# A change to a kernel

A Trainium2 kernel in Tile for eight cores. Each change is traced through the code before it is run; then its result is given, and at the end why.

## The inputs

From the reference program:

~~~python
kernel_name = 'mk_hybrid_d1_jaxref_r8_6f90a3'
~~~

The reference program's inputs, by name, type and shape, before any split over the cores:

~~~text
L0_attn_a_x: bfloat16 [4, 1024, 128]
L0_attn_a_w_attn: bfloat16 [256, 128]
L0_attn_a_b_attn: bfloat16 [256]
L0_attn_a_w_k2: bfloat16 [128, 128]
L0_attn_a_b_k2: bfloat16 [128]
L0_attn_a_w_proj: bfloat16 [128, 128]
L0_attn_a_b_proj: bfloat16 [128]
L0_attn_b_W_in: bfloat16 [128, 512]
L0_attn_b_conv_w: bfloat16 [256, 1, 4]
L0_attn_b_conv_b: bfloat16 [256]
L0_attn_b_W_x: bfloat16 [256, 96]
L0_attn_b_W_dt: bfloat16 [64, 256]
L0_attn_b_b_dt: bfloat16 [256]
L0_attn_b_A_log: bfloat16 [256, 16]
L0_attn_b_D: bfloat16 [256]
L0_attn_b_W_out: bfloat16 [256, 128]
L0_ffn_sw1: bfloat16 [128, 256]
L0_ffn_sw2: bfloat16 [128, 256]
L0_ffn_sw3: bfloat16 [256, 128]
L0_ffn_ew1: bfloat16 [8, 128, 256]
L0_ffn_ew2: bfloat16 [8, 128, 256]
L0_ffn_ew3: bfloat16 [8, 256, 128]
L0_ffn_rw: bfloat16 [128, 8]
L0_ffn_rb: bfloat16 [8]
~~~

## The kernel

This version passes the check below. Parts that the changes do not touch are left out, as marked.

~~~python
import contextlib
import numpy as np
from concourse import mybir, bass
from concourse.libnrt import PhysicalAddress
from concourse.kernels.custom_comms.operand import DstId, remote_transfer
from concourse.kernels.custom_comms.subchip_allgather import plan
# ... lines 7 to 13 stand in the diff
SC = 8.0 ** -0.5
def input_shard_spec():
    return {
        "L0_attn_a_x": (("core_a", "core_b"), None, None),
        "L0_attn_a_w_k2": ("hbm", None),
        "L0_attn_a_b_k2": ("hbm",),
        "L0_attn_b_W_dt": (None, "hbm"),
        "L0_attn_b_b_dt": ("hbm",),
        "L0_attn_b_A_log": ("hbm", None),
        "L0_attn_b_D": ("hbm",),
    }
class K:
    pass
def kernel(tc, ins, outs):
    nc = tc.nc
    V, S, G, PE = nc.vector, nc.scalar, nc.gpsimd, nc.tensor
    i_ = lambda n: ins["L0_" + n]
    k = K()
    with contextlib.ExitStack() as st:
        P = st.enter_context(tc.sbuf_pool(name="sb", bufs=1))
        PS = st.enter_context(tc.psum_pool(name="ps", bufs=1))
        DR = st.enter_context(tc.tile_pool(name="dr", bufs=1, space=bass.MemoryType.DRAM))
        def sb(name, shape, dt=HF, bufs=1):
# ... lines 37 to 53 stand in the diff
                k.table = "exp"
        def silu_table():
# ... lines 56 to 66 stand in the diff
        def send(slot, src_of, dst_of):
            for arm in tc.SwitchCoreId([mybir.EngineType.Pool], n=128):
                me = plan(2, 0)[arm.pa.phys]
                tr = []
                for d, w in enumerate(me.writes):
                    pa = PhysicalAddress.from_phys(w.dst)
                    tr.append(remote_transfer(
                        dst_ids=[DstId(rid=pa.rid, pnc=pa.pnc)], dma_engine_mask=w.engines,
                        remote_sem=cc.sems[slot].sem, src=src_of(d), dst=dst_of(me.rank)))
                cc.remote_dma_fused(tr)
        pid = nc.sync.partition_id()
# ... lines 78 to 80 left out
        ra = pida % 2
        nra = 1 - ra
        table = np.zeros((128, 128 + 128 + 128 + 8 + 256 + 9), np.float32)
        ii = np.arange(128)
        table[:, 0:128] = np.eye(128)
        for a in range(128):
            for b in range(128):
                if a // 32 == b // 32 and a % 32 < 8 and b % 32 < 8:
                    table[a, 128 + b] = 1.0
                if a < b:
                    table[a, 256 + b] = 1.0
        table[:, 384:392] = np.arange(8)[None]
        for f in range(64):
            h, i = f // 8, f % 8
            table[f, 392 + (h // 4) * 128 + 32 * (h % 4) + i] = 1.0
        table[8::32, 648] = 1.0
        for f in range(64):
            table[f, 649 + f // 8] = 1.0
# ... lines 99 to 102 left out
        tabd = nc.inline_tensor(table, name="tabd")
        vsd = nc.inline_tensor(vs, name="vsd")
        xt = sb("xt", [128, 8, D], BF)
        xv = i_("attn_a_x")[0, :, :].rearrange("(n p) d -> p n d", p=128)
        nc.sync.dma_start(out=xt[:, 0:4, :], in_=xv[:, 0:4, :])
        tab = sb("tab", [128, 657], F32)
        nc.scalar.dma_start(out=tab[:], in_=tabd[:, :])
        wnat = sb("wnat", [64, 3, D], BF)
        wa = i_("attn_a_w_attn")
        nc.sync.dma_start(out=wnat[:, 0, :], in_=wa[bass.ds(r * 64, 64), :])
        nc.sync.dma_start(out=wnat[:, 1, :], in_=wa[bass.ds(r * 64 + 128, 64), :])
        nc.scalar.dma_start(out=wnat[:, 2, :], in_=i_("attn_a_w_k2")[:, :])
        bnat = sb("bnat", [64, 3], BF)
        ba = i_("attn_a_b_attn").rearrange("(a b) -> a b", b=1)
        nc.sync.dma_start(out=bnat[:, 0:1], in_=ba[bass.ds(r * 64, 64), :])
        nc.sync.dma_start(out=bnat[:, 1:2], in_=ba[bass.ds(r * 64 + 128, 64), :])
        nc.scalar.dma_start(out=bnat[:, 2:3], in_=i_("attn_a_b_k2").rearrange("(a b) -> a b", b=1)[:, :])
# ... lines 120 to 128 stand in the diff
        nc.sync.dma_start(out=bpr[:], in_=i_("attn_a_b_proj").rearrange("(a b) -> a b", a=1)[:, :])
        w1 = sb("w1", [128, 9, 256], BF)
        w2 = sb("w2", [128, 9, 256], BF)
        w3 = sb("w3", [128, 9, 2, D], BF)
        rw = sb("rw", [128, 8], BF)
        rb = sb("rb", [1, 8], BF)
        nc.sync.dma_start(out=rw[:], in_=i_("ffn_rw")[:, :])
        nc.sync.dma_start(out=rb[:], in_=i_("ffn_rb").rearrange("(a b) -> a b", a=1)[:, :])
        nc.sync.dma_start(out=w1[:, 8, :], in_=i_("ffn_sw1")[:, :])
        nc.sync.dma_start(out=w2[:, 8, :], in_=i_("ffn_sw2")[:, :])
        nc.sync.dma_start(out=w3[:, 8], in_=i_("ffn_sw3")[:, :].rearrange("(a p) d -> p a d", p=128))
        nc.sync.dma_start(out=w1[:, 0:8, :], in_=i_("ffn_ew1")[:, :, :].rearrange("e p h -> p e h"))
        nc.sync.dma_start(out=w2[:, 0:8, :], in_=i_("ffn_ew2")[:, :, :].rearrange("e p h -> p e h"))
        for a in range(2):
            nc.sync.dma_start(out=w3[:, 0:8, a, :], in_=i_("ffn_ew3")[:, a * 128:(a + 1) * 128, :].rearrange("e p d -> p e d"))
        winx = sb("winx", [128, 2, D], BF)
        winz = sb("winz", [128, D], BF)
        cwb = sb("cwb", [128, 2, D, 4], BF)
        cb = sb("cb", [128, 2], BF)
        wx = sb("wx", [128, 2, 96], BF)
        wdt = sb("wdt", [64, D], BF)
        bdt = sb("bdt", [1, D], BF)
        alog = sb("alog", [128, 16], BF)
        dcol = sb("dcol", [128, 1], BF)
        wo = sb("wo", [128, 2, D], BF)
# ... lines 154 to 156 left out
        for o, rr in enumerate((r, nr)):
            nc.sync.dma_start(out=winx[:, o, :], in_=win[:, bass.ds(rr * 128, 128)])
            nc.sync.dma_start(out=cwb[:, o], in_=cw[:, bass.ds(rr * 128, 128), :].to_broadcast([128, 128, 4]))
            nc.sync.dma_start(out=cb[:, o:o + 1], in_=cbd[bass.ds(rr * 128, 128), :])
            nc.sync.dma_start(out=wx[:, o, :], in_=i_("attn_b_W_x")[bass.ds(rr * 128, 128), :])
        nc.sync.dma_start(out=winz[:], in_=win[:, bass.ds(r * 128 + 256, 128)])
        nc.sync.dma_start(out=wdt[:], in_=i_("attn_b_W_dt")[:, :])
        nc.sync.dma_start(out=bdt[:], in_=i_("attn_b_b_dt").rearrange("(a b) -> a b", a=1)[:, :])
        nc.sync.dma_start(out=alog[:], in_=i_("attn_b_A_log")[:, :])
        nc.sync.dma_start(out=dcol[:], in_=i_("attn_b_D").rearrange("(a b) -> a b", b=1)[:, :])
        nc.sync.dma_start(out=wo[:], in_=i_("attn_b_W_out")[:, :].rearrange("(a p) d -> p a d", p=128))
        idf = tab[:, 0:128]
        blockm = tab[:, 128:256]
        strict = tab[:, 256:384]
        row8 = tab[:, 648:649]
        headsel = tab[0:64, 649:657]
        iota8 = tab[:, 384:392]
        idb = sb("idb", [128, 128], BF)
        idh = sb("idh", [128, 128])
        selb = sb("selb", [64, 256], BF)
        vselh = sb("vselh", [128, 64])
        ones = sb("ones", [1, 512])
        G.memset(ones[:], 1.0)
        nhalf = sb("nhalf", [128, 8], F32)
        G.memset(nhalf[:], -0.5)
        V.tensor_copy(idh[:], idf)
        V.tensor_copy(idb[:], idf)
# ... lines 184 to 190 stand in the diff
            for t in range(n):
                V.bn_stats(stt[:, t, :], xin[:, t, :])
                V.bn_aggr(mv[:, t, :], stt[:, t, :])
            G.tensor_scalar(ve[:, 0:n], mv[:, 0:n, 1], 1e-5, None, op0=O.add)
            G.tensor_tensor(ve[:, 0:n], ve[:, 0:n], nhalf[:, 0:n], op=O.pow)
# ... lines 196 to 207 stand in the diff
        V.tensor_scalar(bcol[:, :, 1], bcol[:, :, 1], row8, None, op0=O.add)
        bt = sb("bt", [128, 2], F32)
        V.tensor_scalar(bt[:], bcol[:, :, 2], 0.01 * SC, None, op0=O.mult)
        xn = sb("xn", [128, 8, D])
        xnT = sb("xnT", [128, T + 1])
        qT = sb("qT", [128, 2, T])
        kT = sb("kT", [128, 2, T])
        qaT = sb("qaT", [128, 2, T])
        kaT = sb("kaT", [128, 2, T])
        katok = sb("katok", [128, 8, 256])
        vaug = sb("vaug", [128, 8, 8, 32])
        vsh = sb("vsh", [128, 8, 64])
        yar = sb("yar", [128, 8, 8, 32])
        eau = sb("eau", [128, 8, 8, 32])
# ... lines 222 to 258 stand in the diff
            n = len(ts)
# ... lines 260 to 266 stand in the diff
                V.tensor_copy(katok[:, 4 * hf:4 * hf + 4, g * 128:(g + 1) * 128], ps[:, 0:512].rearrange("p (t f) -> p t f", t=4))
        class Attn:
# ... lines 269 to 280 stand in the diff
                self.i += 1
                off, segs = 0, []
                for kb, dq in pk:
                    segs.append((kb, dq, off, L - 128 * dq))
# ... lines 285 to 291 stand in the diff
                            j = 2 * jp + jj
                            rows = slice(32 * j, 32 * j + 9)
                            PE.matmul(s_[:, jj, o:o + w], lhsT=kT[rows, g, kb * 128:kb * 128 + 128],
                                      rhs=qT[rows, g, c * L + 128 * dq:c * L + L], start=True, stop=True, tile_position=(32 * j, 0))
                    S.activation(pt[:, :, 0:off], s_[:, :, 0:off], A.Exp, scale=SC)
                    for kb, dq, o, w in segs:
                        if kb >= self.kb0:
                            G.affine_select(out=pt[:, :, o:o + 128], in_=pt[:, :, o:o + 128], pattern=[[0, 2], [1, 128]],
                                            compare_op=O.is_ge, fill=0.0, base=0, channel_multiplier=-1)
                    pts.append(pt)
# ... lines 302 to 317 stand in the diff
                    if self.i < len(self.work):
# ... lines 319 to 371 stand in the diff
                        if k.S is not None:
                            PE.matmul(so, lhsT=idh[:], rhs=k.S[:, g, :], start=False, stop=(g == 1))
# ... lines 374 to 380 stand in the diff
                    for j in range(4):
# ... lines 382 to 487 stand in the diff
        dd = sb("dd", [128, 128])
        dcf = sb("dcf", [128, 1], F32)
        k.h = None
        def late_consts():
# ... lines 492 to 498 stand in the diff
            bpr2 = sb("bpr2", [1, D], F32)
            G.tensor_scalar(bpr2[:], bpr[:], 2.0, None, op0=O.mult)
            G.tensor_copy(bprh[:], bpr2[:])
            G.memset(xm[0][:, 0:3], 0.0)
            S.activation(na[:], alog[:], A.Exp)
            G.tensor_scalar(na[:], na[:], -1.0, None, op0=O.mult)
            for o in range(2):
                for q in range(4):
                    G.tensor_tensor(wk[:, o, q, :], winx[:, o, :], cwb[:, o, :, q], op=O.mult)
            G.tensor_copy(cbf[:], cb[:])
# ... lines 509 to 668 stand in the diff
~~~

## The check

Each version is built for the chip and then run in the instruction-level simulator with its race detector on. The run must end, and the outputs must be finite and agree with the reference within bounds. A version can fail by a data race, a semaphore race, a deadlock, NaN or inf, wrong values, a read of memory that it has not written, or a refusal by the build. The simulator fills memory that was never written with NaN and refuses most reads of bytes that still belong to an earlier tile. Tile gives a tile its slot at its first write; tiles of one tag take their slots in the order in which the code first writes them, while other ready work may be reordered; a deadlock over slots is found when the kernel is built.

## Change 1, to the kernel above

~~~diff
--- before.py
+++ after.py
@@ -7,7 +7,7 @@
 A = mybir.ActivationFunctionType
 O = mybir.AluOpType
 BF, HF, F32, U32 = mybir.dt.bfloat16, mybir.dt.float16, mybir.dt.float32, mybir.dt.uint32
-T, D, NCH = 1024, 128, 2
+T, D, NCH = 1024, 128, 4
 L = T // NCH
 LO = L // 2
 NT, NO = L // 128, LO // 128
@@ -37,17 +37,8 @@
             return P.tile(shape, dt, tag=name, name=name, bufs=bufs)
         def pt_(tag, bufs, shape=None, dt=F32):
             return PS.tile(shape or [128, 512], dt, tag=tag, name=tag, bufs=bufs)
-        def sc():
-            return pt_("sc", 2, [128, 2, 512])
-        def pv():
-            return pt_("pv", 1)
-        def ab(c, dt=F32):
-            if c:
-                return pt_("sc", 2, [128, 2, 512] if dt == F32 else [128, 2, 1024], dt)[:, 0, :]
+        def ab(dt=F32):
             return pt_("ab", 2, [128, 512] if dt == F32 else [128, 1024], dt)
-        mm = ab
-        def acc(c):
-            return pv() if c else pt_("acc", 1)
         def exp_table():
             if k.table != "exp":
                 S.preload_act_table_set("natural_log_exp_and_others")
@@ -56,11 +47,11 @@
             if k.table != "silu":
                 S.preload_act_table_set("silu_and_others")
                 k.table = "silu"
-        k.table = None
+        k.table = "exp"
         yfull = [sb(f"yfull{c}", [128, 2, 2, LO]) for c in range(NCH)]
         xm = [sb(f"xm{c}", [128, 3 + L]) for c in range(NCH)]
         yrec = [sb(f"yrec{c}", [128, 2, LO]) for c in range(NCH)]
-        every = [sb(f"every{c}", [128, 8, NO * D], BF) for c in range(NCH)]
+        every = [sb(f"every{c}", [128, 8, D], BF) for c in range(NCH)]
         cc = st.enter_context(tc.collective(
             replica_groups=[list(range(8))],
             shared_outs=[t[:] for t in yfull + xm + yrec + every], sems=4 * NCH))
@@ -120,9 +111,9 @@
         vsel32 = sb("vsel32", [128, 64], F32)
         nc.scalar.dma_start(out=vsel32[:], in_=vsd[bass.ds(ra * 128, 128), :])
         nc.sync.dma_start(out=xt[:, 4:8, :], in_=xv[:, 4:8, :])
-        xo = sb("xo", [128, NCH, NO, D], BF)
+        xo = sb("xo", [128, NCH, D], BF)
         for c in range(NCH):
-            nc.scalar.dma_start(out=xo[:, c], in_=i_("attn_a_x")[0, bass.ds(ra * LO + c * L, LO), :].rearrange("(n p) d -> p n d", p=128))
+            nc.scalar.dma_start(out=xo[:, c], in_=i_("attn_a_x")[0, bass.ds(ra * LO + c * L, LO), :])
         wpn = sb("wpn", [128, D], BF)
         nc.sync.dma_start(out=wpn[:], in_=i_("attn_a_w_proj")[:, :])
         bpr = sb("bpr", [1, D], BF)
@@ -184,7 +175,7 @@
         V.tensor_copy(selb[:], tab[0:64, 392:648])
         V.tensor_copy(vselh[:], vsel32[:])
         S.preload_act_table_set("exp_and_others")
-        def layernorm(xin, n, xout, name):
+        def layernorm(xin, n, xout):
             stt = sb("stt", [128, 8, 6], F32, 2)
             mv = sb("mv", [128, 8, 2], F32, 2)
             ve = sb("ve", [128, 8], F32, 2)
@@ -196,12 +187,13 @@
             for t in range(n):
                 V.tensor_scalar(xout[:, t, :], xin[:, t, :], mv[:, t, 0:1], ve[:, t:t + 1], op0=O.subtract, op1=O.mult)
         wpad = sb("wpad", [128, 3, 256], BF)
+        ps = pt_("sc", 2, [128, 2, 512])
         for m in range(3):
-            ps = ab(0)
-            PE.matmul(ps[:, 0:256], lhsT=wnat[:, m, :], rhs=selb[:], start=True, stop=True)
-            S.copy(wpad[:, m, :], ps[:, 0:256])
+            PE.matmul(ps[:, m // 2, (m % 2) * 256:(m % 2) * 256 + 256], lhsT=wnat[:, m, :], rhs=selb[:], start=True, stop=True)
+        S.copy(wpad[:, 0:2, :].rearrange("p a b -> p (a b)"), ps[:, 0, :])
+        S.copy(wpad[:, 2, :], ps[:, 1, 0:256])
         bcol = sb("bcol", [128, 2, 3], F32)
-        ps = mm(0)
+        ps = ab()
         for g in range(2):
             PE.matmul(ps[:, 3 * g:3 * g + 3], lhsT=selb[:, g * 128:(g + 1) * 128], rhs=bnat[:], start=(g == 0), stop=(g == 1))
         V.tensor_copy(bcol[:], ps[:, 0:6].rearrange("p (g m) -> p g m", g=2))
@@ -222,37 +214,37 @@
         k.S = None
         def xnorm(hf):
             tl = slice(4 * hf, 4 * hf + 4)
-            layernorm(xt[:, tl], 4, xn[:, tl], "a")
-            ps = mm(hf, HF)
+            layernorm(xt[:, tl], 4, xn[:, tl])
+            ps = ab(HF)
             for t in range(4):
                 PE.transpose(ps[:, t * 128:(t + 1) * 128], xn[:, 4 * hf + t, :], idh[:])
             V.tensor_copy(xnT[:, hf * 512:(hf + 1) * 512], ps[:, 0:512])
         def qkv(hf):
             cs = slice(hf * 512, hf * 512 + 512)
-            ps = mm(0)
+            for g in range(2):
+                gs = slice(g * 128, g * 128 + 128)
+                p1 = ab()
+                PE.matmul(p1[:], lhsT=wpad[:, 0, gs], rhs=xnT[:, cs], start=True, stop=True)
+                V.tensor_scalar(qT[:, g, cs], p1[:], bcol[:, g, 0:1], None, op0=O.add)
+                p1 = ab()
+                PE.matmul(p1[:], lhsT=wpad[:, 1, gs], rhs=xnT[:, cs], start=True, stop=True)
+                S.activation(kT[:, g, cs], p1[:], A.Identity, bias=bcol[:, g, 1:2])
+        def vproj(hf):
+            ps = ab()
             for t in range(4):
                 PE.matmul(ps[:, t * 64:(t + 1) * 64], lhsT=xnT[:, hf * 512 + t * 128:hf * 512 + t * 128 + 128], rhs=vselh[:], start=(t == 0), stop=(t == 3))
-            for g in range(2):
-                gs = slice(g * 128, g * 128 + 128)
-                p1 = ab(0)
-                PE.matmul(p1[:], lhsT=wpad[:, 0, gs], rhs=xnT[:, cs], start=True, stop=True)
-                V.tensor_scalar(qT[:, g, cs], p1[:], bcol[:, g, 0:1], None, op0=O.add)
-                p1 = ab(0)
-                PE.matmul(p1[:], lhsT=wpad[:, 1, gs], rhs=xnT[:, cs], start=True, stop=True)
-                S.activation(kT[:, g, cs], p1[:], A.Identity, bias=bcol[:, g, 1:2])
-                if g == 0:
-                    V.tensor_copy(vaug[:, 4 * hf:4 * hf + 4, :, 0:8], ps[:, 0:256].rearrange("p (t h i) -> p t h i", t=4, h=8))
+            V.tensor_copy(vaug[:, 4 * hf:4 * hf + 4, :, 0:8], ps[:, 0:256].rearrange("p (t h i) -> p t h i", t=4, h=8))
         def qkv2(hf):
             cs = slice(hf * 512, hf * 512 + 512)
             for g in range(2):
                 gs = slice(g * 128, g * 128 + 128)
                 V.scalar_tensor_tensor(qaT[:, g, cs], qT[:, g, cs], 0.02, qT[:, g, cs], op0=O.mult, op1=O.min)
-                p2 = ab(0)
+                p2 = ab()
                 PE.matmul(p2[:], lhsT=wpad[:, 2, gs], rhs=xnT[:, cs], start=True, stop=True)
                 S.activation(kaT[:, g, cs], p2[:], A.Tanh, bias=bt[:, g:g + 1], scale=0.01 * SC)
                 V.tensor_scalar(kaT[:, g, cs], kaT[:, g, cs], 0.5 * SC, 0.5 * SC, op0=O.mult, op1=O.add)
         def vshift(ts):
-            ps = mm(0)
+            ps = ab()
             for t in ts:
                 o = t * 128 + 1
                 PE.matmul(ps[:, (t - ts[0]) * 64:(t - ts[0] + 1) * 64], lhsT=xnT[:, o:o + 128], rhs=vselh[:], start=(t == ts[0]), stop=(t == ts[-1]))
@@ -260,7 +252,7 @@
             V.tensor_copy(vsh[:, ts[0]:ts[0] + n, :], ps[:, 0:n * 64].rearrange("p (t f) -> p t f", t=n))
         def katoks(hf):
             for g in range(2):
-                ps = mm(0, HF)
+                ps = ab(HF)
                 for t in range(4):
                     o = hf * 512 + t * 128
                     PE.transpose(ps[:, t * 128:(t + 1) * 128], kaT[:, g, o:o + 128], idh[:])
@@ -269,12 +261,11 @@
             def __init__(self, c):
                 self.c, self.kb0 = c, c * NT
                 kb0 = self.kb0
-                packs = [[(kb, 0)] for kb in range(kb0)] + [[(kb0, 0)], [(kb0 + 1, 1), (kb0 + 3, 3)], [(kb0 + 2, 2)]]
+                packs = [[(2 * i, 0), (2 * i + 1, 0)] for i in range(c)] + [[(kb0, 0), (kb0 + 1, 1)]]
                 self.work = [(g, pk) for g in range(2) for pk in packs]
                 self.i = 0
                 self.pend = []
-                self.y = [None, None]
-                self.done = [False, False]
+                self.y = None
             def score(self):
                 c = self.c
                 g, pk = self.work[self.i]
@@ -285,7 +276,7 @@
                     off += L - 128 * dq
                 pts = []
                 for jp in range(2):
-                    s_ = sc()
+                    s_ = pt_("sc", 2, [128, 2, 512])
                     pt = sb("pt", [128, 2, 512], BF, 6)
                     for kb, dq, o, w in segs:
                         for jj in range(2):
@@ -302,16 +293,12 @@
                 self.pend.append((g, pts, segs))
             def pvmm(self):
                 g, pts, segs = self.pend.pop(0)
-                first = self.y[g] is None
-                if first:
-                    self.y[g] = pv()
+                if self.y is None:
+                    self.y = pt_("pv", 1)
                 for kb, dq, o, w in segs:
                     for j in range(4):
-                        PE.matmul(self.y[g][32 * j:32 * j + 32, 128 * dq:512], lhsT=vaug[:, kb, 4 * g + j, :], rhs=pts[j // 2][:, j % 2, o:o + w],
-                                  start=first, stop=(kb == self.kb0 + 2), tile_position=(0, 32 * j))
-                    first = False
-                if segs[0][0] == self.kb0 + 2:
-                    self.finish(g)
+                        PE.matmul(self.y[32 * j:32 * j + 32, g * L + 128 * dq:g * L + L], lhsT=vaug[:, kb, 4 * g + j, :], rhs=pts[j // 2][:, j % 2, o:o + w],
+                                  start=(kb == 0), stop=(kb == self.kb0 + 1), tile_position=(0, 32 * j))
             def step(self, n=1):
                 exp_table()
                 for _ in range(n):
@@ -319,53 +306,49 @@
                         self.score()
                         if len(self.pend) > 1:
                             self.pvmm()
-                    elif self.pend:
-                        self.pvmm()
-            def finish(self, g):
+            def finish(self):
+                while self.i < len(self.work):
+                    self.step()
+                while self.pend:
+                    self.pvmm()
                 kb0 = self.kb0
                 ysb = sb("ysb", [128, 512], F32, 2)
-                V.tensor_copy(ysb[:], self.y[g][:])
-                ytp = mm(self.c)
-                for t in range(NT):
-                    PE.transpose(ytp[:, t * 128:(t + 1) * 128], ysb[:, t * 128:(t + 1) * 128], idf)
-                rec = sb("rec", [128, NT, 4], F32, 2)
-                yt4 = ytp[:].rearrange("p (t j i) -> p t j i", t=NT, j=4)
+                V.tensor_copy(ysb[:], self.y[:])
+                ytp = ab()
+                for g in range(2):
+                    for t in range(NT):
+                        PE.transpose(ytp[:, (t * 2 + g) * 128:(t * 2 + g + 1) * 128], ysb[:, g * L + t * 128:g * L + (t + 1) * 128], idf)
+                rec = sb("rec", [128, NT, 8], F32, 2)
+                yt4 = ytp[:].rearrange("p (t h i) -> p t h i", t=NT, h=8)
                 V.reciprocal(rec[:], yt4[:, :, :, 8])
                 tsl = slice(kb0, kb0 + NT)
-                for t in range(NT):
-                    V.tensor_tensor(yar[:, kb0 + t, 4 * g:4 * g + 4, 0:8], yt4[:, t, :, 0:8], rec[:, t, :].unsqueeze(2).to_broadcast([128, 4, 8]), op=O.mult)
-                V.tensor_tensor(eau[:, tsl, 4 * g:4 * g + 4, 0:8], vsh[:, tsl].rearrange("p t (h i) -> p t h i", h=8)[:, :, 4 * g:4 * g + 4],
-                                yar[:, tsl, 4 * g:4 * g + 4, 0:8], op=O.subtract)
-        def ma_scores(c, tp):
+                V.tensor_tensor(yar[:, tsl, :, 0:8], yt4[:, :, :, 0:8], rec[:].unsqueeze(3).to_broadcast([128, NT, 8, 8]), op=O.mult)
+                V.tensor_tensor(eau[:, tsl, :, 0:8], vsh[:, tsl].rearrange("p t (h i) -> p t h i", h=8), yar[:, tsl, :, 0:8], op=O.subtract)
+        def ma_scores(c):
             ma = sb("ma", [128, 4, 4, 128], HF, 2)
             for jp in range(2):
-                s_ = [ab(0), ab(0)] if c == 0 else None
-                if c:
-                    s2 = sc()
-                    s_ = [s2[:, 0, :], s2[:, 1, :]]
+                s_ = pt_("sc", 2, [128, 2, 512])
                 for tt in range(2):
-                    t = c * NT + 2 * tp + tt
+                    t = c * NT + tt
                     ts = slice(t * 128, t * 128 + 128)
                     for g in range(2):
                         for jj in range(2):
                             j = 2 * jp + jj
                             rows = slice(32 * j, 32 * j + 8)
-                            PE.matmul(s_[jj][:, tt * 256 + g * 128:tt * 256 + g * 128 + 128], lhsT=kaT[rows, g, ts], rhs=qaT[rows, g, ts],
+                            PE.matmul(s_[:, jj, tt * 256 + g * 128:tt * 256 + g * 128 + 128], lhsT=kaT[rows, g, ts], rhs=qaT[rows, g, ts],
                                       start=True, stop=True, tile_position=(32 * j, 0))
-                if c:
-                    V.tensor_tensor(ma[:, 2 * jp:2 * jp + 2].rearrange("p j a q -> p (j a) q"), s2[:].rearrange("p j (a q) -> p (j a) q", q=128), strict.unsqueeze(1).to_broadcast([128, 8, 128]), op=O.mult)
-                else:
-                    for jj in range(2):
-                        V.tensor_tensor(ma[:, 2 * jp + jj], s_[jj][:].rearrange("p (a q) -> p a q", q=128), strict.unsqueeze(1).to_broadcast([128, 4, 128]), op=O.mult)
+                V.tensor_tensor(ma[:, 2 * jp:2 * jp + 2].rearrange("p j a q -> p (j a) q"), s_[:].rearrange("p j (a q) -> p (j a) q", q=128),
+                                strict.unsqueeze(1).to_broadcast([128, 8, 128]), op=O.mult)
             return ma
-        def ma_out(c, tp, ma, ysend):
-            yT = pv()
+        def ma_out(c, ma):
+            ysend = sb("ysend", [128, 2, 2, LO], HF, 2)
+            yT = pt_("pv", 1)
             for tt in range(2):
-                t = c * NT + 2 * tp + tt
+                t = c * NT + tt
                 ts = slice(t * 128, t * 128 + 128)
                 sn = None
                 if t < 7:
-                    sp = mm(c)
+                    sp = ab()
                     for g in range(2):
                         so = sp[:, g * 128:g * 128 + 128]
                         PE.matmul(so, lhsT=katok[:, t, g * 128:g * 128 + 128], rhs=eau[:, t, 4 * g:4 * g + 4, :].rearrange("p j i -> p (j i)"), start=(g == 0), stop=(g == 1 and k.S is None))
@@ -374,7 +357,7 @@
                     sn = sb("Sst", [128, 2, 128], HF, 3)
                     V.tensor_tensor(sn[:], sp[:, 0:256].rearrange("p (g f) -> p g f", g=2), blockm.unsqueeze(1).to_broadcast([128, 2, 128]), op=O.mult)
                 for g in range(2):
-                    yo = yT[:, g * 256 + tt * 128:g * 256 + tt * 128 + 128]
+                    yo = yT[:, tt * 256 + g * 128:tt * 256 + g * 128 + 128]
                     PE.matmul(yo, lhsT=yar[:, t, 4 * g:4 * g + 4, :].rearrange("p j i -> p (j i)"), rhs=idh[:], start=(tt == 0 and g == 0), stop=False)
                     if k.S is not None:
                         PE.matmul(yo, lhsT=k.S[:, g, :], rhs=qaT[:, g, ts], start=False, stop=False)
@@ -382,106 +365,98 @@
                         PE.matmul(yo[32 * j:32 * j + 32], lhsT=eau[:, t, 4 * g + j, :], rhs=ma[:, j, tt * 2 + g, :], start=False, stop=(tt == 1 and g == 1), tile_position=(0, 32 * j))
                 if sn is not None:
                     k.S = sn
-            half, pos = (2 * tp) // NO, (2 * tp) % NO
-            V.tensor_copy(ysend[:, half, :, pos * 128:pos * 128 + 256], yT[:].rearrange("p (g t) -> p g t", g=2))
-        def ma_all(c, mid=None):
-            ysend = sb("ysend", [128, 2, 2, LO], HF, 2)
-            for tp in range(NT // 2):
-                ma_out(c, tp, ma_scores(c, tp), ysend)
-                if mid:
-                    mid()
+            V.tensor_copy(ysend[:].rearrange("p a g t -> p (a g t)"), yT[:])
+            return ysend
+        def e1(c, ysend):
             send(c, lambda d: ysend[:, d], lambda s: yfull[c][:, s])
-        x1 = [sb(f"x1_{c}", [128, NO, D], F32) for c in range(NCH)]
-        x2 = [sb(f"x2_{c}", [128, NO, D], F32) for c in range(NCH)]
-        x3 = [sb(f"x3_{c}", [128, NO, D], F32) for c in range(NCH)]
+        x1 = [sb(f"x1_{c}", [128, D], F32) for c in range(NCH)]
+        x2 = [sb(f"x2_{c}", [128, D], F32) for c in range(NCH)]
+        x3 = [sb(f"x3_{c}", [128, D], F32) for c in range(NCH)]
+        x4 = [sb(f"x4_{c}", [128, D], BF) for c in range(NCH)]
         wpp = sb("wpp", [128, 4, 128], BF)
         bprh = sb("bprh", [1, D], BF)
         def proj(c):
-            cc.wait_inc(cc.sems[c], 16, acquire=[yfull[c][:]])
-            ps = mm(c)
-            for t in range(NO):
-                o = ps[:, t * 128:(t + 1) * 128]
-                PE.matmul(o, lhsT=ones[:, 0:128], rhs=bprh[:], start=(t == 0), stop=False)
-                for s in range(2):
-                    for g in range(2):
-                        PE.matmul(o, lhsT=yfull[c][:, s, g, t * 128:(t + 1) * 128], rhs=wpp[:, 2 * s + g, :], start=False, stop=(t == NO - 1 and s == 1 and g == 1))
-            V.tensor_tensor(x1[c][:].rearrange("p t d -> p (t d)"), ps[:, 0:LO], xo[:, c].rearrange("p t d -> p (t d)"), op=O.add)
-        def ffn_head(c, xin):
+            cc.wait_inc(cc.sems[c], 16, acquire=[yfull[c][:]], expected_ns=2500)
+            ps = ab()
+            PE.matmul(ps[:, 0:128], lhsT=ones[:, 0:128], rhs=bprh[:], start=True, stop=False)
+            for s in range(2):
+                for g in range(2):
+                    PE.matmul(ps[:, 0:128], lhsT=yfull[c][:, s, g, :], rhs=wpp[:, 2 * s + g, :], start=False, stop=(s == 1 and g == 1))
+            V.tensor_tensor(x1[c][:], ps[:, 0:128], xo[:, c], op=O.add)
+        def normT(xin, name):
+            xf = sb("xf", [128, 1, D], HF, 2)
+            layernorm(xin[:].unsqueeze(1), 1, xf)
+            ps = ab(HF)
+            PE.transpose(ps[:, 0:128], xf[:, 0, :], idh[:])
+            xT = sb(name, [128, LO], HF, 2)
+            V.tensor_copy(xT[:], ps[:, 0:128])
+            return xT
+        def ffn_head(xin):
             f = K()
-            f.c, f.xin = c, xin
-            xf = sb("xf", [128, NO, D], HF, 2)
-            layernorm(xin, NO, xf, "f")
-            ps = mm(c, HF)
-            for t in range(NO):
-                PE.transpose(ps[:, t * 128:(t + 1) * 128], xf[:, t, :], idh[:])
-            xT = f.xT = sb("xT", [128, LO], HF, 2)
-            V.tensor_copy(xT[:], ps[:, 0:LO])
-            lg = mm(c)
-            for t in range(NO):
-                o = lg[:, t * 8:t * 8 + 8]
-                PE.matmul(o, lhsT=xT[:, t * 128:(t + 1) * 128], rhs=rw[:], start=(t == 0), stop=False)
-                PE.matmul(o, lhsT=ones[:, 0:128], rhs=rb[:], start=False, stop=(t == NO - 1))
-            lgs = sb("lgs", [128, NO, 8], F32, 2)
-            mx = sb("mx", [128, NO, 8], F32, 2)
-            mi = sb("mi", [128, NO, 8], U32, 2)
-            mf = sb("mf", [128, NO, 2], F32, 2)
-            gd = sb("gd", [128, NO], F32, 2)
-            gw = sb("gw", [128, NO, 2], F32, 2)
-            g1 = sb("g1", [128, NO, 8], F32, 2)
-            g2 = sb("g2", [128, NO, 8], F32, 2)
-            gt = f.gt = sb("gt", [128, NO, 8], HF, 2)
-            V.tensor_copy(lgs[:], lg[:, 0:NO * 8].rearrange("p (t e) -> p t e", t=NO))
-            for t in range(NO):
-                V.max(mx[:, t, :], lgs[:, t, :])
-                V.max_index(mi[:, t, :], mx[:, t, :], lgs[:, t, :])
-            V.tensor_copy(mf[:], mi[:, :, 0:2])
-            V.tensor_tensor(gd[:], mx[:, :, 0], mx[:, :, 1], op=O.subtract)
+            f.xin = xin
+            xT = f.xT = normT(xin, "xT")
+            lg = ab()
+            PE.matmul(lg[:, 0:8], lhsT=xT[:], rhs=rw[:], start=True, stop=False)
+            PE.matmul(lg[:, 0:8], lhsT=ones[:, 0:128], rhs=rb[:], start=False, stop=True)
+            lgs = sb("lgs", [128, 8], F32, 2)
+            mx = sb("mx", [128, 8], F32, 2)
+            mi = sb("mi", [128, 8], U32, 2)
+            mf = sb("mf", [128, 2], F32, 2)
+            gd = sb("gd", [128, 1], F32, 2)
+            gw = sb("gw", [128, 2], F32, 2)
+            g1 = sb("g1", [128, 8], F32, 2)
+            g2 = sb("g2", [128, 8], F32, 2)
+            gt = f.gt = sb("gt", [128, 8], HF, 2)
+            V.tensor_copy(lgs[:], lg[:, 0:8])
+            V.max(mx[:], lgs[:])
+            V.max_index(mi[:], mx[:], lgs[:])
+            V.tensor_copy(mf[:], mi[:, 0:2])
+            V.tensor_tensor(gd[:], mx[:, 0:1], mx[:, 1:2], op=O.subtract)
             silu_table()
             S.activation(gd[:], gd[:], A.Tanh, scale=0.5)
-            V.tensor_scalar(gw[:, :, 0], gd[:], 0.5, 0.5, op0=O.mult, op1=O.add)
-            V.tensor_scalar(gw[:, :, 1], gd[:], -0.5, 0.5, op0=O.mult, op1=O.add)
-            for t in range(NO):
-                V.tensor_scalar(g1[:, t, :], iota8, mf[:, t, 0:1], gw[:, t, 0:1], op0=O.is_equal, op1=O.mult)
-                V.tensor_scalar(g2[:, t, :], iota8, mf[:, t, 1:2], gw[:, t, 1:2], op0=O.is_equal, op1=O.mult)
+            V.tensor_scalar(gw[:, 0:1], gd[:], 0.5, 0.5, op0=O.mult, op1=O.add)
+            V.tensor_scalar(gw[:, 1:2], gd[:], -0.5, 0.5, op0=O.mult, op1=O.add)
+            V.tensor_scalar(g1[:], iota8, mf[:, 0:1], gw[:, 0:1], op0=O.is_equal, op1=O.mult)
+            V.tensor_scalar(g2[:], iota8, mf[:, 1:2], gw[:, 1:2], op0=O.is_equal, op1=O.mult)
             V.tensor_tensor(gt[:], g1[:], g2[:], op=O.add)
+            f.xg = sb("xg", [128, 8, LO], HF, 2)
             return f
-        def ffn_body(f, xout, mid=None):
-            c, xT, gt = f.c, f.xT, f.gt
-            xg = sb("xg", [128, 8, LO], HF, 1)
-            da = acc(c)
+        def gates(f):
+            for eh in range(2):
+                s_ = ab()
+                for e4 in range(4):
+                    PE.matmul(s_[:, e4 * 128:(e4 + 1) * 128], lhsT=f.gt[:, 4 * eh + e4:4 * eh + e4 + 1].to_broadcast([128, 128]), rhs=idh[:], start=(e4 == 0), stop=(e4 == 3))
+                V.tensor_tensor(f.xg[:, 4 * eh:4 * eh + 4, :], s_[:].rearrange("p (b c) -> p b c", b=4), f.xT[:].unsqueeze(1).to_broadcast([128, 4, LO]), op=O.mult)
+        def ffn_body(f, xout):
+            silu_table()
+            items = [(e, h) for e in [8] + list(range(8)) for h in range(2)]
+            grps = [items[0:2]] + [items[2 + 4 * i:6 + 4 * i] for i in range(4)]
+            da = pt_("acc", 1)
             pend = []
-            silu_table()
-            def down(last):
-                e, h, hh = pend.pop(0)
-                for t in range(NO):
-                    PE.matmul(da[:, t * 128:(t + 1) * 128], lhsT=hh[:, t * 128:(t + 1) * 128], rhs=w3[:, e, h, :],
-                              start=(e == 8 and h == 0 and t == 0), stop=(last and t == NO - 1))
-            for e in [8] + list(range(8)):
-                if e % 2 == 0 and e < 8:
-                    s_ = ab(c)
-                    for e4 in range(2):
-                        for t in range(NO):
-                            o = e4 * LO + t * 128
-                            PE.matmul(s_[:, o:o + 128], lhsT=gt[:, t, e + e4:e + e4 + 1].to_broadcast([128, 128]), rhs=idh[:],
-                                      start=(e4 == 0 and t == 0), stop=(e4 == 1 and t == NO - 1))
-                    V.tensor_tensor(xg[:, e:e + 2, :], s_[:, 0:2 * LO].rearrange("p (b c) -> p b c", b=2), xT[:].unsqueeze(1).to_broadcast([128, 2, LO]), op=O.mult)
-                xr = xT[:] if e == 8 else xg[:, e, :]
-                for h in range(2):
-                    s_ = ab(c)
-                    PE.matmul(s_[:, 0:LO], lhsT=w1[:, e, h * 128:(h + 1) * 128], rhs=xT[:], start=True, stop=True)
-                    PE.matmul(s_[:, 256:256 + LO], lhsT=w2[:, e, h * 128:(h + 1) * 128], rhs=xr, start=True, stop=True)
-                    sl = sb("sl", [128, LO], HF, 4)
-                    S.activation(sl[:], s_[:, 0:LO], A.Silu)
-                    hh = sb("hh", [128, LO], HF, 4)
-                    V.tensor_tensor(hh[:], sl[:], s_[:, 256:256 + LO], op=O.mult)
-                    pend.append((e, h, hh))
-                    if len(pend) > 2:
-                        down(False)
-                if mid:
-                    mid()
+            def down():
+                its, hh = pend.pop(0)
+                for i, (e, h) in enumerate(its):
+                    PE.matmul(da[:, 0:128], lhsT=hh[:, i * 128:(i + 1) * 128], rhs=w3[:, e, h, :], start=(e == 8 and h == 0), stop=(e == 7 and h == 1))
+            for gi, its in enumerate(grps):
+                n = len(its) * 128
+                pa = ab()
+                for i, (e, h) in enumerate(its):
+                    PE.matmul(pa[:, i * 128:(i + 1) * 128], lhsT=w1[:, e, h * 128:(h + 1) * 128], rhs=f.xT[:], start=True, stop=True)
+                sl = sb("sl", [128, 512], HF, 3)
+                S.activation(sl[:, 0:n], pa[:, 0:n], A.Silu)
+                pb = ab()
+                for i, (e, h) in enumerate(its):
+                    PE.matmul(pb[:, i * 128:(i + 1) * 128], lhsT=w2[:, e, h * 128:(h + 1) * 128], rhs=f.xT[:] if e == 8 else f.xg[:, e, :], start=True, stop=True)
+                hh = sb("hh", [128, 512], HF, 3)
+                V.tensor_tensor(hh[:, 0:n], sl[:, 0:n], pb[:, 0:n], op=O.mult)
+                pend.append((its, hh))
+                if gi == 0:
+                    gates(f)
+                if len(pend) > 1:
+                    down()
             while pend:
-                down(len(pend) == 1)
-            V.tensor_tensor(xout[:].rearrange("p t d -> p (t d)"), da[:, 0:LO], f.xin[:].rearrange("p t d -> p (t d)"), op=O.add)
+                down()
+            V.tensor_tensor(xout[:], da[:, 0:128], f.xin[:], op=O.add)
         wk = sb("wk", [128, 2, 4, D])
         cbf = sb("cbf", [128, 2], F32)
         na = sb("na", [128, 16], F32)
@@ -492,7 +467,7 @@
             wpz = sb("wpz", [128, 4, 4, 32], BF)
             G.memset(wpz[:], 0.0)
             G.tensor_copy(wpz[:, :, :, 0:8], wpn[:].rearrange("p (s j i) -> p s j i", s=4, j=4))
-            ps = mm(0, BF)
+            ps = ab(BF)
             for s in range(4):
                 PE.transpose(ps[:, s * 128:(s + 1) * 128], wpz[:, s].rearrange("p j i -> p (j i)"), idb[:])
             V.tensor_copy(wpp[:].rearrange("p s d -> p (s d)"), ps[:, 0:512])
@@ -509,160 +484,140 @@
             G.tensor_copy(dcf[:], dcol[:])
             G.tensor_scalar(dd[:], idf, dcf[:, 0:1], None, op0=O.mult)
         def mamba_in(c):
-            xf = sb("xf2", [128, NO, D], HF, 2)
-            layernorm(x2[c], NO, xf, "m")
-            ps = mm(c, HF)
-            for t in range(NO):
-                PE.transpose(ps[:, t * 128:(t + 1) * 128], xf[:, t, :], idh[:])
-            xT = sb("xT2", [128, LO], HF, 2)
-            V.tensor_copy(xT[:], ps[:, 0:LO])
+            xT = normT(x2[c], "xT2")
             send(NCH + c, lambda d: xT[:], lambda s: xm[c][:, 3 + s * LO:3 + (s + 1) * LO])
         class Mamba:
             def __init__(self, c):
                 self.c = c
             def head(self):
                 c = self.c
-                cc.wait_inc(cc.sems[NCH + c], 16, acquire=[xm[c][:]])
+                cc.wait_inc(cc.sems[NCH + c], 16, acquire=[xm[c][:]], expected_ns=2500)
                 if c:
                     V.tensor_copy(xm[c][:, 0:3], xm[c - 1][:, L:L + 3])
                 silu_table()
-                xc = self.xc = sb("xc", [128, 2, 512], HF, 2)
+                xc = self.xc = sb("xc", [128, 2, L], HF, 2)
+                s_ = ab()
                 for o in range(2):
-                    s_ = ab(c)
                     for q in range(4):
-                        PE.matmul(s_[:], lhsT=wk[:, o, q, :], rhs=xm[c][:, q:q + L], start=(q == 0), stop=(q == 3))
-                    S.activation(xc[:, o, :], s_[:], A.Silu, bias=cbf[:, o:o + 1])
-                zp = ab(c)
-                PE.matmul(zp[:], lhsT=winz[:], rhs=xm[c][:, 3:3 + L], start=True, stop=True)
-                self.zs = sb("zs", [128, 512], HF, 2)
-                S.activation(self.zs[:], zp[:], A.Silu)
-                xd = mm(c)
+                        PE.matmul(s_[:, o * L:(o + 1) * L], lhsT=wk[:, o, q, :], rhs=xm[c][:, q:q + L], start=(q == 0), stop=(q == 3))
                 for o in range(2):
-                    PE.matmul(xd[0:96, :], lhsT=wx[:, o, :], rhs=xc[:, o, :], start=(o == 0), stop=(o == 1))
-                xds = self.xds = sb("xds", [96, 512], HF, 2)
-                V.tensor_copy(xds[:], xd[0:96, :])
-                scr = DR.tile([32, 512], HF, tag=f"scr{c}", name=f"scr{c}")
+                    S.activation(xc[:, o, :], s_[:, o * L:(o + 1) * L], A.Silu, bias=cbf[:, o:o + 1])
+                zp = ab()
+                PE.matmul(zp[:, 0:L], lhsT=winz[:], rhs=xm[c][:, 3:3 + L], start=True, stop=True)
+                self.zs = sb("zs", [128, L], HF, 2)
+                S.activation(self.zs[:], zp[:, 0:L], A.Silu)
+                xd = ab()
+                for o in range(2):
+                    PE.matmul(xd[0:96, 0:L], lhsT=wx[:, o, :], rhs=xc[:, o, :], start=(o == 0), stop=(o == 1))
+                xds = self.xds = sb("xds", [96, L], HF, 2)
+                V.tensor_copy(xds[:], xd[0:96, 0:L])
+                scr = DR.tile([32, L], HF, tag=f"scr{c}", name=f"scr{c}")
                 nc.sync.dma_start(out=scr[:, :], in_=xds[64:96, :])
-                self.bcs = []
-                for q in range(4):
-                    bc = sb("bc", [128, 2, 4, 512], HF, 2)
+                self.bc = [sb("bcB", [128, 16, L], HF, 1), sb("bcC", [128, 16, L], HF, 1)]
+                for h in range(2):
                     for w in range(2):
-                        nc.sync.dma_start(out=bc[:, w], in_=scr[16 * w + 4 * q:16 * w + 4 * q + 4, :].unsqueeze(0).to_broadcast([128, 4, 512]))
-                    self.bcs.append(bc)
+                        nc.sync.dma_start(out=self.bc[w][:, 8 * h:8 * h + 8], in_=scr[16 * w + 8 * h:16 * w + 8 * h + 8, :].unsqueeze(0).to_broadcast([128, 8, L]))
             def softplus(self):
-                c, xc, xds = self.c, self.xc, self.xds
-                dl = ab(c)
-                PE.matmul(dl[:], lhsT=bdt[:], rhs=ones[:], start=True, stop=False)
-                PE.matmul(dl[:], lhsT=wdt[:], rhs=xds[0:64, :], start=False, stop=True)
-                t1 = sb("t1", [128, 512], F32)
-                self.delta = delta = sb("delta", [128, 512], F32, 2)
-                S.activation(t1[:], dl[:], A.Abs)
+                xc, xds = self.xc, self.xds
+                dl = ab()
+                PE.matmul(dl[:, 0:L], lhsT=bdt[:], rhs=ones[:, 0:L], start=True, stop=False)
+                PE.matmul(dl[:, 0:L], lhsT=wdt[:], rhs=xds[0:64, :], start=False, stop=True)
+                t1 = sb("t1", [128, L], F32, 2)
+                self.delta = delta = sb("delta", [128, L], F32, 2)
+                S.activation(t1[:], dl[:, 0:L], A.Abs)
                 exp_table()
                 S.activation(t1[:], t1[:], A.Exp, scale=-1.0)
                 S.activation(t1[:], t1[:], A.Ln, bias=1.0)
-                V.scalar_tensor_tensor(delta[:], dl[:], 0.0, t1[:], op0=O.max, op1=O.add)
-                self.u = sb("u", [128, 512], HF, 2)
+                V.scalar_tensor_tensor(delta[:], dl[:, 0:L], 0.0, t1[:], op0=O.max, op1=O.add)
+                self.u = sb("u", [128, L], HF, 2)
                 V.tensor_tensor(self.u[:], delta[:], xc[:, 0, :], op=O.mult)
-                self.yp = acc(c)
-                PE.matmul(self.yp[:], lhsT=dd[:], rhs=xc[:, 0, :], start=True, stop=False)
                 self.hn = sb("hn", [128, 16], HF, 2)
-            def quad(self, q, mid=None):
+                self.hc = sb("hc", [128, 16, L], HF, 1)
+            def quad(self, q):
                 exp_table()
-                dA = sb("dA", [128, 4, 512], HF, 2)
-                bb = sb("bb", [128, 4, 512], HF, 2)
-                hs = sb("hs", [128, 4, 512], HF, 2)
-                hc = sb("hc", [128, 4, 512], HF, 2)
+                dA = sb("dA", [128, 4, L], HF, 4)
+                bb = sb("bb", [128, 4, L], HF, 2)
+                hs = sb("hs", [128, 4, L], HF, 2)
+                n4 = slice(4 * q, 4 * q + 4)
                 for n in range(4):
                     S.activation(dA[:, n, :], self.delta[:], A.Exp, scale=na[:, 4 * q + n:4 * q + n + 1])
-                    if mid:
-                        mid()
-                for p in range(2):
-                    G.tensor_tensor(bb[:, 2 * p:2 * p + 2], self.bcs[q][:, 0, 2 * p:2 * p + 2], self.u[:].unsqueeze(1).to_broadcast([128, 2, 512]), op=O.mult)
+                G.tensor_tensor(bb[:], self.bc[0][:, n4], self.u[:].unsqueeze(1).to_broadcast([128, 4, L]), op=O.mult)
                 for n in range(4):
                     V.tensor_tensor_scan(hs[:, n, :], dA[:, n, :], bb[:, n, :], 0.0 if k.h is None else k.h[:, 4 * q + n:4 * q + n + 1], O.mult, O.add)
-                V.tensor_tensor(hc[:], hs[:], self.bcs[q][:, 1], op=O.mult)
-                V.tensor_copy(self.hn[:, 4 * q:4 * q + 4], hs[:, :, 511])
-                for n in range(4):
-                    PE.matmul(self.yp[:], lhsT=idh[:], rhs=hc[:, n, :], start=False, stop=(q == 3 and n == 3))
+                V.tensor_tensor(self.hc[:, n4], hs[:], self.bc[1][:, n4], op=O.mult)
+                V.tensor_copy(self.hn[:, n4], hs[:, :, L - 1])
             def tail(self):
                 k.h = self.hn
                 c = self.c
-                ym = sb("ym", [128, 512], HF, 2)
-                V.tensor_tensor(ym[:], self.yp[:], self.zs[:], op=O.mult)
+                yp = ab()
+                PE.matmul(yp[:, 0:L], lhsT=dd[:], rhs=self.xc[:, 0, :], start=True, stop=False)
+                for n in range(16):
+                    PE.matmul(yp[:, 0:L], lhsT=idh[:], rhs=self.hc[:, n, :], start=False, stop=(n == 15))
+                ym = sb("ym", [128, L], HF, 2)
+                V.tensor_tensor(ym[:], yp[:, 0:L], self.zs[:], op=O.mult)
                 send(2 * NCH + c, lambda d: ym[:, d * LO:(d + 1) * LO], lambda s: yrec[c][:, s])
         def mamba_out(c):
-            cc.wait_inc(cc.sems[2 * NCH + c], 16, acquire=[yrec[c][:]])
-            ps = mm(c)
-            for t in range(NO):
-                for s in range(2):
-                    PE.matmul(ps[:, t * 128:(t + 1) * 128], lhsT=yrec[c][:, s, t * 128:(t + 1) * 128], rhs=wo[:, s, :], start=(t == 0 and s == 0), stop=(t == NO - 1 and s == 1))
-            V.tensor_tensor(x3[c][:].rearrange("p t d -> p (t d)"), ps[:, 0:LO], x2[c][:].rearrange("p t d -> p (t d)"), op=O.add)
-        ov = outs[0][:, :, :].rearrange("b (c n p) d -> c p b n d", c=NCH, p=128)
-        x4s = [sb(f"x4_{c}", [128, NO, D], BF) for c in range(NCH)]
+            cc.wait_inc(cc.sems[2 * NCH + c], 16, acquire=[yrec[c][:]], expected_ns=2500)
+            ps = ab()
+            for s in range(2):
+                PE.matmul(ps[:, 0:128], lhsT=yrec[c][:, s, :], rhs=wo[:, s, :], start=(s == 0), stop=(s == 1))
+            V.tensor_tensor(x3[c][:], ps[:, 0:128], x2[c][:], op=O.add)
+        ov = outs[0][:, :, :].rearrange("b (c r p) d -> c p b r d", c=NCH, p=128)
         def bcast(c):
-            cc.remote_dma_broadcast_einops(every[c][:], x4s[c][:].rearrange("p t d -> p (t d)"), remote_sem=cc.sems[3 * NCH + c], repeat="R p f -> S p R f")
+            cc.remote_dma_broadcast_einops(every[c][:], x4[c][:], remote_sem=cc.sems[3 * NCH + c], repeat="R p f -> S p R f")
         def store(c):
             cc.wait_inc(cc.sems[3 * NCH + c], 16, acquire=[every[c][:]])
-            ev = every[c][:].rearrange("p (b r) (t d) -> p b (r t) d", b=4, t=NO)
-            for b in range(4):
-                (nc.sync if b % 2 else nc.scalar).dma_start(out=ov[c, :, b], in_=ev[:, b])
+            ev = every[c][:].rearrange("p (b r) d -> p b r d", b=4)
+            for r_ in range(2):
+                nc.sync.dma_start(out=ov[c, :, :, r_], in_=ev[:, :, r_])
         with tc.manual_schedule(engines={mybir.EngineType.Activation}):
             G.memset(xnT[:, T:T + 1], 0.0)
             xnorm(0)
             G.memset(vaug[:], 0.0)
             G.memset(vaug[:, :, :, 8:9], 1.0)
             qkv(0)
-            a0 = Attn(0)
-            a0.step(1)
+            vproj(0)
+            qkv2(0)
+            AT = [Attn(c) for c in range(NCH)]
+            M = [Mamba(c) for c in range(NCH)]
+            AT[0].step(1)
+            G.memset(yar[:], 0.0)
+            G.memset(eau[:], 0.0)
+            vshift([0, 1, 2])
+            katoks(0)
+            AT[0].finish()
+            e1(0, ma_out(0, ma_scores(0)))
             xnorm(1)
-            G.memset(yar[:], 0.0)
-            qkv2(0)
-            a0.step(2)
-            G.memset(eau[:], 0.0)
-            vshift([0, 1, 2, 3])
-            katoks(0)
-            a0.step(2)
             qkv(1)
-            a0.step(4)
+            vproj(1)
+            qkv2(1)
             late_consts()
-            qkv2(1)
-            a1 = Attn(1)
-            a1.step(1)
-            ma_all(0, lambda: a1.step(2))
-            proj(0)
-            a1.step(2)
-            vshift([4, 5, 6, 7])
-            katoks(1)
-            f0 = ffn_head(0, x1[0])
-            ffn_body(f0, x2[0])
-            mamba_in(0)
-            a1.step(20)
-            m0 = Mamba(0)
-            m0.head()
-            m0.softplus()
-            ma_all(1)
-            m0.quad(0)
-            m0.quad(1)
-            proj(1)
-            f1 = ffn_head(1, x1[1])
-            ffn_body(f1, x2[1])
-            mamba_in(1)
-            m0.quad(2)
-            m0.quad(3)
-            m0.tail()
-            mamba_out(0)
-            f20 = ffn_head(0, x3[0])
-            m1 = Mamba(1)
-            m1.head()
-            ffn_body(f20, x4s[0])
-            m1.softplus()
-            for q in range(4):
-                m1.quad(q)
-            bcast(0)
-            store(0)
-            m1.tail()
-            mamba_out(1)
-            f21 = ffn_head(1, x3[1])
-            ffn_body(f21, x4s[1])
-            bcast(1)
-            store(1)
+            for c in range(NCH + 1):
+                if c and c < NCH:
+                    AT[c].step(1)
+                if c:
+                    M[c - 1].softplus()
+                    for q in range(4):
+                        M[c - 1].quad(q)
+                        if c < NCH:
+                            AT[c].step(2)
+                if c and c < NCH:
+                    AT[c].finish()
+                    if c == 1:
+                        vshift([3, 4, 5, 6, 7])
+                        katoks(1)
+                    e1(c, ma_out(c, ma_scores(c)))
+                if c:
+                    M[c - 1].tail()
+                if c < NCH:
+                    proj(c)
+                    f = ffn_head(x1[c])
+                    ffn_body(f, x2[c])
+                    mamba_in(c)
+                    M[c].head()
+                if c:
+                    mamba_out(c - 1)
+                    f = ffn_head(x3[c - 1])
+                    ffn_body(f, x4[c - 1])
+                    bcast(c - 1)
+                    store(c - 1)
~~~

### Trace

**Step 1. Hunks.**
- Constants: `NCH` 4, so `L`=256, `LO`=128, `NT`=2, `NO`=1.
- Helpers: `sc`, `pv`, `mm`, `acc` go; `ab(dt)` always uses tag `ab`, 2 buffers. `k.table` starts at `"exp"`. `every` becomes [128,8,128].
- `xo` loses its `n` dimension. `layernorm` loses `name`.
- `wpad`: three matmuls into one two-bank `sc` tile, two copies.
- `qkv` splits into `qkv` and `vproj`; `vshift` and `katoks` use `ab`.
- `Attn`: packs for 256-token chunks, both `g` in one `pv` bank; `finish` is now called explicitly.
- `ma_scores`/`ma_out`: one two-tile call per chunk; `e1` sends.
- `proj`, `normT`, `ffn_head`, `gates`, `ffn_body`: one token tile; `gates` takes experts in groups of four.
- `Mamba`: tiles `bcB`, `bcC`, `hc`; `yp` moves to `tail`.
- `bcast`, `store`: new layouts.
- The schedule becomes a loop over five trips.

**Step 2. PSUM space.** `sc` takes 2 × 2 banks, `ab` 2, `pv` 1, `acc` 1. That is 8 banks of 8, so it fits.

**Step 3. `wpad` and the activation table.** m=0 goes to bank 0 columns 0:256, m=1 to bank 0 columns 256:512, m=2 to bank 1 columns 0:256. Each is a single-matmul group. The second `start=True` in bank 0 clears status bits, not data, as the Trainium skill's PSUM page states. `ps[:, 0, :]` has 512 written columns, matching the two `wpad` rows.

Does `k.table = "exp"` skip a load that `Ln` needs? The preload of `exp_and_others` stands before the schedule. `Ln` occurs only in `softplus`, first for M[0] on trip c=1. By then `ffn_head` and `head` on trip 0 called `silu_table()`, so `exp_table()` loads the set with both functions. Closed.

**Step 4. Attention packs.** c=0: `[(0,0),(1,1)]`, widths 256 and 128, `off`=384. c=1: `[(0,0),(1,0)]`, `off`=512, then `[(2,0),(3,1)]`, `off`=384. c=3: three full packs, then `[(6,0),(7,1)]`. The two `j` of one `jp` go to two banks of `s_`, so row tiles do not share a bank within a tile.

Can the shared `pv` bank lose sums? `start=(kb == 0)` for g=1 clears the bits of the bank in quadrant `j`, g=0's columns included. The work list holds every g=0 pack before g=1, and `pend.pop(0)` keeps that order. g=0 has therefore finished accumulating and its data stays. Within g=0, kb=0 covers the full 256 columns, and later blocks add.

**Step 5. `finish` layout.** Transposes go to column `(t * 2 + g) * 128`: four of 128 fill 512 fp32. The view `(t h i)` with t=2, h=8, i=32 gives `h = 4g + j`, and column 8 is the denominator from `vaug[:, :, :, 8:9]`. `rec` is [128,2,8], broadcast to [128,2,8,8]. Shapes agree.

The last line is:

`V.tensor_tensor(eau[:, tsl, :, 0:8], vsh[:, tsl]..., yar[:, tsl, :, 0:8], op=O.subtract)`

with `tsl = slice(kb0, kb0 + NT)`. It reads `vsh` tiles 0,1 for c=0; 2,3 for c=1; 4,5 for c=2; 6,7 for c=3. Who writes them beforehand?

**Step 6. Writers of `vsh`.** The only printed writer is `V.tensor_copy(vsh[:, ts[0]:ts[0] + n, :], ...)` in `vshift`. No memset of `vsh` is printed, while `yar` and `eau` do get one. The schedule calls `vshift([0, 1, 2])` before `AT[0].finish()`, writing tiles 0, 1, 2. Tile 3 is left because its shifted window needs `xnT` column 512, which comes from `xnorm(1)`.

c=0: `AT[0].finish()` reads tiles 0 and 1, both written.

c=1, in the order of the code:
- `AT[1].step(1)`, then M[0]'s `softplus` and `quad`s with `AT[1].step(2)`;
- `AT[c].finish()`, which reads `vsh[:, 2:4]`;
- only then `if c == 1: vshift([3, 4, 5, 6, 7])`.

Tile 2 is written; tile 3 is not. Dependencies follow the code's order, so the later write in `vshift` is ordered after this read and cannot supply it. `vsh` already has its slot from the first `vshift`, and bytes 3·64·2 to 4·64·2 of each partition have had no write. This is a read of never-written memory, met on every schedule.

**Step 7. Consequence.** The unwritten bytes hold NaN. The subtraction would put NaN in `eau[:, 3]`, which feeds `sp` for t=3, hence `k.S`, and `yT` of chunk 1 onward. The replaced code called `vshift([4, 5, 6, 7])` before `a1.step(20)` reached chunk 1's `finish`. Moving that call below `finish` broke the order for tile 3 alone; tiles 4 to 7 are written before c=2 and c=3.

**Step 8. `ma_out` and sends.** `yT` columns are `tt*256 + g*128`, matching `ysend` [2,2,128] as (half, g, token). The bank's only `start` is the first matmul, covering all four quadrants; later columns find clear bits and overwrite. `katoks(1)` on trip 1 precedes `ma_out(1)`, but chunk 1 uses `katok` tiles 2, 3 from `katoks(0)`. Semaphore slots run 0 to 15 with `sems=4 * NCH` = 16; each is used once and waited for 16.

**Step 9. FFN, Mamba, buffers.** Groups are 2,4,4,4,4 items. `gates(f)` runs after group 0, before any `f.xg` read in group 1. `da` starts at e=8,h=0 only and stops at e=7,h=1. Each `pa` is released by Silu and each `pb` by the product, so two `ab` slots suffice.

`bcB`, `bcC` and `hc` have one buffer: M[c].head() writes the first two after M[c-1]'s quads, and M[c]'s `hc` follows M[c-1].tail(). No slot cycle appears. `hn` has two buffers for the previous and current state. Whole-tile sizes shrink or stay near the old ones, so no space sum is needed.

**Step 10. Output.** `ov` splits 1024 as c=4, r=2, p=128; `every` is viewed as (b r) with b=4. Each `store` DMA moves [128,4,128] on both sides. `expected_ns` is a builder argument whose definition is not printed.

**Step 11. Forecast.** One certain fault stands: `AT[1].finish()` reads `vsh[:, 3]` before `vshift([3, 4, 5, 6, 7])` writes it. The build should raise nothing against this, since the tile has a slot and the shapes agree. The first failure is expected to be the read of unwritten memory, with NaN in `eau` as its direct trace; the cause is ranked above that symptom.

Verdict before the run: it reads memory that it has not written, or goes out of bounds (chance of passing: 4 in 100).

### Result

The version read memory that it had not written, or went out of bounds.

~~~text
concourse.bass_interp.WorkerFailure: Worker process crashed during simulation: 1 (exit code 1), 2 (exit code 1), 7 (exit code 1), 8 (exit code 1)
Worker 1 raised RuntimeError: Attempt to read data for sbuf tensor vsh_223 (id: 62) accessed memory that's partially uninitialized
(The other workers' errors are in this exception's `raised`, and on stderr.)
~~~

## Trying a fix

Steps 6 and 7 found this fault. The message's `vsh_223` is the tile `vsh`, and "partially uninitialized" fits `vsh[:, 2:4]` in `AT[1].finish()`: tile 2 is written, tile 3 is not. The same block's `katoks(1)` comes ahead of its first reader and may move along.

~~~diff
--- before.py
+++ after.py
@@ -603,8 +603,8 @@
                             AT[c].step(2)
                 if c and c < NCH:
-                    AT[c].finish()
                     if c == 1:
                         vshift([3, 4, 5, 6, 7])
                         katoks(1)
+                    AT[c].finish()
                     e1(c, ma_out(c, ma_scores(c)))
                 if c:
~~~

`vshift([3, 4, 5, 6, 7])` now writes tile 3 before chunk 1's `finish`; its inputs come from `xnorm(1)` and the memset of column `T`, both before the loop. It fills 320 of 512 columns of an `ab` bank. `katoks(1)` has `kaT` from `qkv2(1)`. Both use short-lived `ab` tiles, so no slot cycle appears and no space is added. The remaining risk is a fault in later chunks that the early stop hid. Chance of passing: 87 in 100.

The patched version passed the check.

The run confirms that the patched version passes this check; it was not run on a chip. The patch cures the fault, since `vsh[:, 3]` holds its real value before the read. No part of the change is given up. Moving `katoks(1)` was not needed: chunk 1 uses `katok` tiles 2 and 3 from `katoks(0)`, and no run tested the two moves apart. The `vshift` call could also stand before the loop, after `xnorm(1)`. The note before the run left out an input: tile 3 also reads `xnT` columns 385 to 511, which `xnorm(0)` writes, earlier still.

## Why change 1 failed

The deciding rule, that a version can fail by a read of memory that it has not written, comes from the check. A later write in the code is ordered behind the earlier read, so no reordering can supply it. Before the change, both `vshift` calls stood ahead of the `a1.step(20)` that reached chunk 1's `finish`. A chip would be harmed too: whatever bytes lay in tile 3 would enter `eau[:, 3]`, then `yT` and `k.S`.

The trace in hindsight. The forecast was right, and by the true cause. Step 6 decided it: it listed the writers of `vsh`, followed each chunk's read and found tile 3 written too late. Its byte range, 384 to 512 per partition, recounts correctly, as does the need of tile 3 for `xnT` column 512. Step 7's account of the old order also holds: seven chunk 1 packs are scored before `a1.step(20)`, so its first `finish` comes within that call.

One sentence of step 7 is inexact: in the replaced code tile 3 was written by `vshift([0, 1, 2, 3])`, not by the `vshift([4, 5, 6, 7])` it names, so moving that call alone would not have left tile 3 unwritten. The change dropped tile 3 from the first call, gave it to the second, and placed the second after `AT[1].finish()`.

Step 9's remark that tile sizes shrink or stay near the old ones is also inexact. One `hc`, `sl` or `hh` tile doubles; with their buffers, `hc` stays at 8192 bytes per partition, while `sl` and `hh` grow from 2048 to 3072 each. The build had room for them.

The patched version settles the doubts about PSUM space, the `exp` table, single-buffer tiles and the unprinted meaning of `expected_ns` only as far as this check goes. The trace named no second fault, and the run showed none.

To carry over. When a change splits chunks more finely and regroups the calls that fill a shared tile, list, for each chunk's first read, which indices are written by then, including the index whose input arrives with the next half.
